# A change to a kernel

A Trainium2 kernel in raw Bass. Each change is traced through the code before it is run; then its result is given, and at the end why.

## The inputs

From the reference program:

~~~python
kernel_name = 'mk_vit_tower_d1_tok_img768_r4_dad0ba'
~~~

The reference program's inputs, by name, type and shape:

~~~text
x: float32 [16, 128, 192, 1]
L0_tok_dw_w: float32 [192, 1, 7, 1]
L0_tok_pw_w: float32 [192, 192]
L0_tok_pw_b: float32 [192]
L0_tok_ln_g: float32 [192]
L0_tok_ln_b: float32 [192]
L0_attn_W_attn: float32 [192, 576]
L0_attn_b_attn: float32 [576]
L0_attn_W_proj: float32 [192, 192]
L0_attn_b_proj: float32 [192]
L0_ffn_Wr: float32 [192, 8]
L0_ffn_w1: float32 [8, 192, 768]
L0_ffn_w3: float32 [8, 192, 768]
L0_ffn_w2: float32 [8, 768, 192]
L0_ffn_s1: float32 [192, 768]
L0_ffn_s3: float32 [192, 768]
L0_ffn_s2: float32 [768, 192]
~~~

## The kernel

This version passes the check below. Parts that the changes do not touch are left out, as marked.

~~~python
from contextlib import ExitStack
import concourse.bass as bass
from concourse import mybir
ALU = mybir.AluOpType
ACT = mybir.ActivationFunctionType
AX = mybir.AxisListType
F32 = mybir.dt.float32
F32R = mybir.dt.float32r
BF16 = mybir.dt.bfloat16
I32 = mybir.dt.int32
RADD = bass.bass_isa.ReduceOp.add
NB, L, D = 16, 128, 192
N = NB * L
DC = 96
DA, DB = 128, D - 128
DW = D + DB
HI_A, HI_LO_B, LO_A = range(3)
TAPS = 7
NH, HS = 12, 16
HG = 3
NG = NH // HG
NE, INNER = 8, 768
IC = INNER // 128
RW = DW + NE + 1
CAP = (N * 2 * 5 // 4) // NE
CT = CAP // 128
HALF = CAP // 2
GT = 4
GN = GT * L
NEG = -1.0e30
ACTIVE = range(-4, NB + 2)
FIRST, LAST = 2, 11
BITS = 30
class Tile:
    def __init__(self, const, reg=None):
        self.const, self.reg = const, reg
    def __add__(self, k):
        return Tile(self.const + k, self.reg)
    @property
    def v(self):
        return self.const if self.reg is None else self.reg * 2 + self.const
    @property
    def pair(self):
        return self.const // 2 if self.reg is None else self.reg + self.const // 2
    @property
    def parity(self):
        return self.const % 2
    def inside(self):
        return self.reg is not None or 0 <= self.const < NB
    def after(self, k):
        return self.reg is not None or self.const >= k
def vit_tower(nc, xT, dw, pwT, pw_b, ln_g, ln_b, wqkv, b_attn, wproj, b_proj, wr, w13, w2,
              s13, s2, out):
    with ExitStack() as ctx:
        def sb(name, shape, dt=F32, scope=ctx):
            return scope.enter_context(nc.sbuf_tensor(name, shape, dt))
        def ps(name, shape, dt=F32):
            return ctx.enter_context(nc.psum_tensor(name, shape, dt))
        def sem(name):
            return ctx.enter_context(nc.semaphore(name))
        slots_in = nc.dram_tensor("slots_in", [NE * CAP + 2 * N, RW], F32).ap()
        acc = nc.dram_tensor("acc", [1 + N + 2 * CAP, D], F32).ap()
# ... lines 63 to 67 left out
        H = sb("H", [128, NB, D])
# ... lines 69 to 74 left out
        RT = [rt[:, i] for i in range(8)]
        RS = [sb(f"rs{i}", [128, NB]) for i in range(4)]
# ... lines 77 to 101 left out
        def sa(name, shape, dt=F32):
            return sb(name, shape, dt, ctx_a)
        xb = sa("xb", [DC, 2, 2, L + TAPS - 1])
        dw_sb = sa("dw_sb", [DC, 2, TAPS])
        cv = sa("cv", [DC + 1, 2, 2, L])
        pw_sb = sa("pw_sb", [DC + 1, 2, D])
        g_bc = sa("g_bc", [128, D])
# ... lines 109 to 137 left out
        oT = sa("oT", [128, HG, L])
        hrow = sa("hrow", [128, D])
        xn2s = sa("xn2s", [128, DW])
        ctx_a.close()
        sgf = sb("sgf", [128, 2, 2, GN])
        sg, gf = sgf[:, 0], sgf[:, 1]
        lgT = sgf[0:NE].rearrange("p a b n -> p (a b n)")
        G = sb("G", [128, 2, IC, CAP], F32R)
        xgs = sb("xgs", [128, 2, 3, CAP], F32R)
        ys = sb("ys", [128, 2, CT, D])
        flat_xn2 = xn2[:].rearrange("p t d -> p (t d)")
        xg = flat_xn2[:, 0:2 * CT * RW].rearrange("p (q t d) -> p q t d", q=2, t=CT)
        bank_qv = ps("bank_qv", [128, 512])
        bank_k = ps("bank_k", [128, 512])
        bank_s = [ps(f"bank_s{g}", [128, 512]) for g in range(NG)]
        bank_o = ps("bank_o", [128, 512])
        bank_y = ps("bank_y", [128, 512])
        up_a, up_b = bank_s[0:2], bank_s[2:4]
        down = [bank_o, bank_y]
        turn = [bank_qv, bank_k]
        s_x = [sem("s_x0"), sem("s_x1")]
        s_dw = sem("s_dw")
        s_wa = sem("s_wa")
        s_bc = sem("s_bc")
        s_cst = sem("s_cst")
        s_cd = sem("s_cd")
        s_pc = sem("s_pc")
        s_conv = sem("s_conv")
        s_y = sem("s_y")
        s_ln = sem("s_ln")
        s_r1 = sem("s_r1")
        s_r2 = sem("s_r2")
        s_r3 = sem("s_r3")
        s_relu = sem("s_relu")
        s_h1b = sem("s_h1b")
        s_t1 = sem("s_t1")
        s_xnt = sem("s_xnt")
        s_k = sem("s_k")
        s_qvm = sem("s_qvm")
        s_qv = sem("s_qv")
        s_kt = sem("s_kt")
        s_kbd = sem("s_kbd")
        s_s = sem("s_s")
        s_max = sem("s_max")
        s_exp = sem("s_exp")
        s_rinv = sem("s_rinv")
        s_norm = sem("s_norm")
        s_ptm = sem("s_ptm")
        s_pt = sem("s_pt")
        s_pv = sem("s_pv")
        s_o = sem("s_o")
        s_proj = sem("s_proj")
        s_l3 = sem("s_l3")
        s_t2 = sem("s_t2")
        s_xn2t = sem("s_xn2t")
# ... lines 193 to 206 left out
        s_rex = sem("s_rex")
        s_thr = sem("s_thr")
        s_cnt = sem("s_cnt")
        s_tot = sem("s_tot")
        s_pre = sem("s_pre")
        s_ix = sem("s_ix")
        s_scat = sem("s_scat")
        s_sw = sem("s_sw")
        s_xg = [sem("s_xg0"), sem("s_xg1")]
        s_u = sem("s_u")
        s_silu = sem("s_silu")
        s_mul = sem("s_mul")
        s_d = sem("s_d")
        s_ye = sem("s_ye")
        s_xt = sem("s_xt")
        s_xte = sem("s_xte")
        s_xhi = sem("s_xhi")
        s_add = [sem("s_add0"), sem("s_add1")]
        s_info = sem("s_info")
        s_sh = sem("s_sh")
        s_y1 = sem("s_y1")
        s_unused = sem("s_unused")
        s_wt = sem("s_wt")
        s_base = sem("s_base")
        s_out = sem("s_out")
        N_ZERO = -(-NE * CAP * RW // 128 // (2 * CT * D))
        N_WA = 5
        FREE = 2
        ADDED = 16 * CT
        SH = NB // GT
        PLACE = 1
        HELP = PLACE + 1
        HI_AT = 3
        PIECES = 11
        EARLY = 5
        TURN_AT = ((0, 1), (2,), (3, 4), (), ())
        U_E0, D_E0 = SH * IC, SH * GT
        def search_at(grp, chunk=None, tile=None):
            if grp == 0:
                return tile is not None or chunk >= 2
            return grp == 1 and chunk is not None
        def steps(eng, body):
            for i in ACTIVE:
                if i < FIRST or i > LAST:
                    body(Tile(i))
                elif i == FIRST:
                    with eng.Fori(0, (LAST - FIRST + 1) // 2) as r:
                        body(Tile(FIRST, r))
                        body(Tile(FIRST + 1, r))
        block = ctx.enter_context(nc.Block())
        @block.sync
        def _(sp):
            def load_x(b):
                if b.after(2):
                    sp.wait_ge(s_conv, b.v * 14 - 14)
                sp.dma_start(xb[:, b.parity, :, :], xT[:, :, bass.ds(b.v, 1), :].rearrange(
                    "p c o n -> p c (o n)")).then_inc(s_x[b.parity], 16)
            load_x(Tile(0))
            sp.dma_start(dw_sb[:], dw).then_inc(s_dw, 16)
            load_x(Tile(1))
            sp.dma_start(pw_sb[0:DC], pwT).then_inc(s_wa, 16)
            sp.dma_start(pw_sb[DC:DC + 1, 1, :], pw_b).then_inc(s_wa, 16)
            sp.dma_start(g_bc[:], ln_g.partition_broadcast(128)).then_inc(s_bc, 16)
            sp.dma_start(b_bc[:], ln_b.partition_broadcast(128)).then_inc(s_bc, 16)
            sp.dma_start(wqkv_sb[0:DC], wqkv).then_inc(s_wa, 16)
            sp.dma_start(wqkv_sb[DC:DC + 1, 1, :], b_attn).then_inc(s_wa, 16)
            sp.dma_start(bproj_bc[:], b_proj.partition_broadcast(128)).then_inc(s_bc, 16)
            sp.dma_start(wproj_sb[:], wproj).then_inc(s_wa, 16)
            sp.dma_start(wr_raw[:, 0], wr[0:DA]).then_inc(s_sw, 16)
            for half in (wr_raw[0:DB, 1], wr_raw[DB:128, 1]):
                sp.dma_start(half, wr[DA:D]).then_inc(s_sw, 16)
            def load_w(gate_up, w_down, hi=None, low=None):
                if low is not None:
                    sp.wait_ge(s_hiw, hi)
                    sp.wait_ge(s_low, low(4))
                sp.dma_start(raw_a[:], gate_up[0:DA]).then_inc(s_raw[0], 16)
                if low is not None:
                    sp.wait_ge(s_low, low(8))
                sp.dma_start(raw_b[0:DB], gate_up[DA:D]).then_inc(s_raw[1], 16)
                sp.dma_start(raw_b[DB:128], gate_up[DA:D]).then_inc(s_raw[1], 16)
                if low is not None:
                    sp.wait_ge(s_low, low(PIECES))
                sp.dma_start(raw_2[:], w_down).then_inc(s_raw[2], 16)
# ... lines 290 to 292 left out
            def load_expert(e):
                load_w(w13[bass.ds(e.v, 1)].rearrange("o p w n -> p (o w) n"),
                       w2[bass.ds(e.v, 1)].rearrange("o p c n -> p (o c) n"),
                       e.v * 3 + 3, lambda n: e.v * PIECES + n)
# ... lines 297 to 306 left out
            def store_base(grp):
                sp.wait_ge(s_ye, GT * (grp + 1) + FREE)
                sp.dma_start(acc[1 + grp * GN:1 + (grp + 1) * GN, :].rearrange("(t p) d -> p t d", p=128),
                             H[:, grp * GT:(grp + 1) * GT, :]).then_inc(s_base, 16)
            for grp in range(HELP):
                store_base(grp)
            def load_xg(e):
                sp.dma_start(xg[:, e.parity], slots_in[bass.ds(e.v * CAP, CAP), :].rearrange(
                    "(t p) d -> p t d", p=128)).then_inc(s_xg[e.parity], 16)
            sp.wait_ge(s_scat, 16 * 2 * NB)
            load_xg(Tile(0))
# ... lines 318 to 320 left out
            def expert(e):
                sp.wait_ge(s_xt, e.v * CT + CT)
                sp.wait_ge(s_info, e.v * 3 + 3)
                load_xg(e + 2)
                load_expert(e + 2)
# ... lines 326 to 328 left out
            for p in range(2):
                sp.wait_ge(s_add[p], ADDED * (NE // 2) + 16)
            sp.dma_start(out.rearrange("b n d -> (b n) d"), acc[1:1 + N, :]).then_inc(s_out, 16)
            sp.wait_ge(s_out, 16)
        @block.gpsimd
        def _(pool):
# ... lines 335 to 371 left out
            def rsqrt(n, eps, done, b, stats):
                pool.wait_ge(s_l3 if n == 2 else s_ln, stats)
                g.tensor_tensor(ve[:, n], mv[:, n, 1:2], eps[:], ALU.add).then_inc(done, 1)
                pool.wait_ge(done, b.v * 2 + 1)
                g.tensor_tensor(rstd[:, n], ve[:, n], mhalf[:], ALU.pow).then_inc(done, 1)
            def split_lo(job, par, n):
                m, k = (n // 4, n % 4) if n < 8 else (2, n - 8)
                half, cols = k // 2, slice(k % 2 * (INNER // 2), (k % 2 + 1) * (INNER // 2))
                if m == 0:
                    lo, raw, hi = wa[:, par, 1, half, cols], raw_a[:, half, cols], wa[:, par, 0, half, cols]
                elif m == 1:
                    lo, raw, hi = wb_lo[:, par, half, cols], raw_b[0:DB, half, cols], wb_hi[0:DB, par, half, cols]
                else:
                    pair = slice(2 * k, 2 * k + 2)
                    lo, raw, hi = w2s[:, par, pair, 1], raw_2[:, pair], w2s[:, par, pair, 0]
                pool.wait_ge(s_hiw, job * 3 + (m + 1))
                g.tensor_tensor(lo, raw, hi.bitcast(F32), ALU.subtract).then_inc(s_low, 1)
            def g_lo(u, par, c, c0, n):
                pool.wait_ge(s_hi, u + 1)
                g.tensor_tensor(G[:, 1, c, c0:c0 + n], gf[:, par, 0:n], G[:, 0, c, c0:c0 + n].bitcast(F32),
                                ALU.subtract).then_inc(s_lo, 1)
            def norm(b, k):
                pool.wait_ge(s_rinv, b.v * NG + (k + 1))
                g.tensor_tensor(probs[:, k], probs[:, k],
                                rinv[:, HG * k:HG * (k + 1)].unsqueeze(2).to_broadcast([128, HG, L]),
                                ALU.mult).then_inc(s_norm, 1)
            def keys(b):
                pool.wait_ge(s_kt, b.v + 1)
                if b.after(1):
                    pool.wait_ge(s_s, b.v * NG)
                g.tensor_tensor(kbd[:, 1], kT[:, 1].unsqueeze(1).to_broadcast([DC, 6, L]),
                                headmask[:].unsqueeze(2).to_broadcast([DC, 6, L]), ALU.mult).then_inc(s_kbd, 1)
            def step(i):
                b = i
                if b.inside():
                    norm(b, 0)
                n = i + 2
                if n.inside():
                    rsqrt(0, eps1, s_r1, n, n.v * 7 + 2)
                if b.inside():
                    norm(b, 1)
                    norm(b, 2)
                    norm(b, 3)
                m = i + -1
                if m.inside():
                    rsqrt(2, eps2, s_r3, m, m.v * 5 + 3)
                if (i + 1).inside():
                    keys(i + 1)
                if n.inside():
                    rsqrt(1, eps2, s_r2, n, n.v * 7 + 6)
                if n.inside():
                    pool.wait_ge(s_relu, n.v + 1)
                    g.tensor_tensor(H[:, bass.ds(n.v, 1)].rearrange("p o d -> p (o d)"), h1[:], bproj_bc[:],
                                    ALU.add).then_inc(s_h1b, 1)
                if i.reg is None:
                    for n in {LAST + 2: (0, 1), LAST + 3: (2, 3), LAST + 4: (4, 5, 6, 7),
                              LAST + 5: (8, 9, 10)}.get(i.const, ()):
                        split_lo(0, 0, n)
# ... lines 430 to 434 left out
            for p in range(2):
                pool.dma_start(acc[1 + N + p * CAP:1 + N + (p + 1) * CAP, :].rearrange("(t p) d -> p t d", p=128),
                               ys[:, p]).then_inc(s_add[p], 16)
            done = 0
            def all_sums():
                nonlocal done
                done += 1
                pool.wait_ge(s_cnt, done)
                g.partition_all_reduce(tot[:].rearrange("p k e -> p (k e)"), cnt[:].rearrange("p k e -> p (k e)"),
                                       128, RADD).then_inc(s_tot, 1)
# ... lines 445 to 461 left out
            for j in range(2):
                pool.wait_ge(s_ix, j + 1)
                for t in range(NB):
                    pool.indirect_dma_start(slots_in, bass.IndirectOffsetOnAxis(ap=dst_i[:, j, t:t + 1], axis=0),
                                            xn2[:, t, :], None).then_inc(s_scat, 16)
            def rows_ready(e, t):
                if t == 1:
                    before = e.pair if e.parity == 0 else e.pair + 1
                    pool.wait_ge(s_add[1 - e.parity], before * ADDED + 16)
                pool.wait_ge(s_ye, e.v * CT + (D_E0 + t + 1 + FREE))
            def add_rows(e, t):
                pool.indirect_dma_start(acc, bass.IndirectOffsetOnAxis(ap=row_i[:, e.parity, t:t + 1], axis=0),
                                        ys[:, e.parity, t, :], None, compute_op=ALU.add,
                                        ).then_inc(s_add[e.parity], 16)
            def expert(e, more):
                for c in range(IC):
                    g_lo(e.v * (2 * IC) + (U_E0 + IC + c), c % 2, c, HALF, HALF)
                    if 1 <= c <= EARLY and more:
                        split_lo(e.v + 2, e.parity, c - 1)
                if more:
                    for n in range(EARLY, PIECES - CT + 1):
                        split_lo(e.v + 2, e.parity, n)
                for t in range(1, CT):
                    rows_ready(e, t)
                    if more:
                        split_lo(e.v + 2, e.parity, PIECES - CT + t)
                    if t == 1:
                        add_rows(e, 0)
                    add_rows(e, t)
            pool.wait_ge(s_base, 16 * SH)
            with pool.Fori(0, NE // 2 - 1) as r:
                expert(Tile(0, r), True)
                expert(Tile(1, r), True)
            expert(Tile(NE - 2), True)
            expert(Tile(NE - 1), False)
        @block.scalar
        def _(act):
            s = nc.scalar
            def exp(b, k):
                act.wait_ge(s_max, b.v * NG + (k + 1))
                if b.after(1):
                    act.wait_ge(s_ptm, b.v * NG + (k + 1 - NG))
                for h in range(HG):
                    c = HG * k + h
                    last = s.activation(probs[:, k, h], bank_s[k][:, h * L:(h + 1) * L], ACT.Exp,
                                        bias=nmax[:, c:c + 1], accum_out=rsum[:, c:c + 1])
                last.then_inc(s_exp, 1)
            def evac_qv(b):
                act.wait_ge(s_qvm, b.v + 1)
                if b.after(1):
                    act.wait_ge(s_s, b.v * NG)
                s.activation(qT[:].rearrange("p c n -> p (c n)"), bank_qv[0:DC, 0:2 * L], ACT.Copy,
                             scale=float(HS) ** -0.5).then_inc(s_qv, 1)
                if b.after(2):
                    act.wait_ge(s_pv, b.v - 1)
                s.activation(vs[:, b.parity, :, 0:HS], bank_qv[:, 2 * L:2 * L + D].rearrange(
                    "p (h d) -> p h d", h=NH), ACT.Copy).then_inc(s_qv, 1)
            def evac_k(b):
                act.wait_ge(s_k, b.v + 1)
                if b.after(1):
                    act.wait_ge(s_kbd, b.v * 2)
                s.activation(kT[:].rearrange("p c n -> p (c n)"), bank_k[0:DC, 0:2 * L], ACT.Copy).then_inc(s_kt, 1)
            def relu(b):
                act.wait_ge(s_ln, b.v * 7 + 4)
                if b.after(1):
                    act.wait_ge(s_h1b, b.v)
                s.activation(h1[:], un[:], ACT.Relu).then_inc(s_relu, 1)
            def evac_pt(b, k):
                act.wait_ge(s_ptm, b.v * NG + (k + 1))
                if b.after(1):
                    act.wait_ge(s_pv, b.v)
                s.activation(pT[:, HG * k:HG * (k + 1)].rearrange("p h n -> p (h n)"),
                             bank_s[k][:, 0:HG * L], ACT.Copy).then_inc(s_pt, 1)
            def evac_o(b):
                act.wait_ge(s_pv, b.v + 1)
                if b.after(1):
                    act.wait_ge(s_proj, b.v)
                s.activation(oT[:].rearrange("p h n -> p (h n)"), bank_o[:, 0:HG * L], ACT.Copy).then_inc(s_o, 1)
            def evac_t2(b):
                act.wait_ge(s_t2, b.v + 1)
                s.activation(xs[:, HI_A:HI_LO_B + 1, bass.ds(b.v * L, L)],
                             bank_k[:, 0:2 * L].rearrange("p (c n) -> p c n", c=2), ACT.Copy).then_inc(s_xn2t, 1)
            def copy_rows(b):
                act.wait_ge(s_l3, b.v * 5 + 5)
                s.activation(H[:, bass.ds(b.v, 1)].rearrange("p o d -> p (o d)"), hrow[:], ACT.Copy)
                s.activation(xn2[:, bass.ds(b.v, 1), 0:DW].rearrange("p o d -> p (o d)"), xn2s[:], ACT.Copy).then_inc(s_hc, 1)
            def evac_t1(b):
                act.wait_ge(s_t1, b.v + 1)
                if b.after(1):
                    act.wait_ge(s_qvm, b.v)
                s.activation(xnT[0:DC].rearrange("p c n -> p (c n)"), bank_qv[0:DC, 0:2 * L],
                             ACT.Copy).then_inc(s_xnt, 1)
            def step(i):
                if i.inside():
                    exp(i, 0)
                if (i + -2).inside():
                    evac_t2(i + -2)
                if (i + 1).inside():
                    evac_t1(i + 1)
                if i.inside():
                    for k in range(1, NG - 1):
                        exp(i, k)
                if (i + 1).inside():
                    evac_k(i + 1)
                if i.inside():
                    exp(i, NG - 1)
                if (i + 1).inside():
                    evac_qv(i + 1)
                if (i + 2).inside():
                    relu(i + 2)
                if i.inside():
                    for k in range(NG):
                        evac_pt(i, k)
                    evac_o(i)
                if (i + -1).inside():
                    copy_rows(i + -1)
                if i.reg is None and i.const == NB - 1:
                    for grp in range(SH - 1):
                        evac_logits(grp)
                if i.reg is None and LAST < i.const <= LAST + 3:
                    split_hi(0, 0, i.const - LAST - 1)
            def evac_logits(grp):
                act.wait_ge(s_lg, grp + 1)
                s.activation(lgT[:, grp * GN:(grp + 1) * GN], bank_s[grp][0:NE, 0:GN], ACT.Copy).then_inc(s_lgc, 1)
            def split_hi(job, par=0, n=None):
                for k, (hi, raw) in enumerate(((wa[:, par, 0], raw_a[:]), (wb_hi[:, par], raw_b[:]),
                                               (w2s[:, par, :, 0], raw_2[:]))):
                    if n is None or k == n:
                        loads = 32 if k == 1 else 16
                        act.wait_ge(s_raw[k], job * loads + loads)
                        s.activation(hi, raw, ACT.Copy).then_inc(s_hiw, 1)
            act.wait_ge(s_cd, 4)
            steps(act, step)
            evac_logits(SH - 1)
            act.wait_ge(s_rt, 2)
            s.activation(RT[1][:], RT[1][:], ACT.Exp).then_inc(s_rex, 1)
            def silu(u, u_par, n):
                act.wait_ge(s_u, u + 1)
                act.wait_ge(s_mul, u + 1)
                s.activation(sg[:, u_par, 0:n], up_a[u_par][:, 0:n], ACT.Silu).then_inc(s_silu, 1)
            def g_hi(u, par, c):
                act.wait_ge(s_mul, u + (FREE + 1))
                s.activation(G[:, 0, c, 0:GN], gf[:, par, 0:GN], ACT.Copy).then_inc(s_hi, 1)
            for grp in range(SH):
                for c in range(IC):
                    u = grp * IC + c
                    silu(u, c % 2, GN)
                    if grp < HELP and c >= 1:
                        g_hi(u - 1, (c - 1) % 2, c - 1)
                    if grp == 0 and 1 <= c < 4:
                        split_hi(1, 1, c - 1)
                if grp < HELP:
                    g_hi(grp * IC + IC - 1, (IC - 1) % 2, IC - 1)
            def expert(e, more):
                for hf in range(2):
                    for c in range(IC):
                        silu(e.v * (2 * IC) + (U_E0 + hf * IC + c), c % 2, HALF)
                        if hf == 0 and c == 3 and more:
                            act.wait_ge(s_d, e.v * CT + D_E0)
                        if HI_AT <= hf * IC + c < HI_AT + 3 and more:
                            split_hi(e.v + 2, e.parity, hf * IC + c - HI_AT)
                for t in range(CT):
                    if t == 0:
                        act.wait_ge(s_add[e.parity], e.pair * ADDED + 16)
                        act.wait_ge(s_info, e.v * 3 + 3)
                    act.wait_ge(s_d, e.v * CT + (D_E0 + t + 1))
                    s.activation(ys[:, e.parity, t, :], down[(e.const * CT + t) % 2][:, 0:D],
                                 ACT.Copy, scale=wslot[:, e.parity, t:t + 1]).then_inc(s_y1, 1)
            act.wait_ge(s_zero, 16 * N_ZERO)
            for p in range(2):
                act.wait_ge(s_add[p], 16)
            with act.Fori(0, NE // 2 - 1) as r:
                expert(Tile(0, r), True)
                expert(Tile(1, r), True)
            expert(Tile(NE - 2), True)
            expert(Tile(NE - 1), False)
        @block.tensor
        def _(pe):
            mm = nc.tensor.matmul
            def rows(c):
                return slice(0, DC + c)
            def pointwise(b):
                pe.wait_ge(s_conv, b.v * 14 + 14)
                if b.after(1):
                    pe.wait_ge(s_ln, b.v * 7 - 4)
                for c in range(2):
                    last = mm(bank_y[:, 0:D], cv[rows(c), b.parity, c], pw_sb[rows(c), c], start=c == 0, stop=c == 1)
                last.then_inc(s_y, 1)
            def turn_xn(b):
                pe.wait_ge(s_ln, b.v * 7 + 7)
                if b.after(1):
                    pe.wait_ge(s_qv, b.v * 2)
                for c in range(2):
                    last = nc.tensor.transpose(bank_qv[0:DC, c * L:(c + 1) * L], xn[:, c * DC:(c + 1) * DC], ident[:])
                last.then_inc(s_t1, 1)
            def qkv(b):
                pe.wait_ge(s_xnt, b.v + 1)
                if b.after(3):
                    pe.wait_ge(s_xlo, b.v * 2 - 4)
                if b.after(1):
                    pe.wait_ge(s_kt, b.v)
                for m in range(2):
                    for c in range(2):
                        last = mm(bank_k[0:DC, m * L:(m + 1) * L], wqkv_sb[rows(c), c, D + m * DC:D + (m + 1) * DC],
                                  xnT[rows(c), c], start=c == 0, stop=c == 1)
                last.then_inc(s_k, 1)
                for m in range(2):
                    for c in range(2):
                        mm(bank_qv[0:DC, m * L:(m + 1) * L], wqkv_sb[rows(c), c, m * DC:(m + 1) * DC],
                           xnT[rows(c), c], start=c == 0, stop=c == 1)
# ... lines 672 to 675 left out
            def scores(b, banks):
                if banks[0] == 0:
                    pe.wait_ge(s_qv, b.v * 2 + 1)
                    pe.wait_ge(s_kbd, b.v * 2 + 2)
                for k in banks:
                    if b.after(1):
                        pe.wait_ge(s_pt, b.v * NG + (k + 1 - NG))
                    m, h0 = k // 2, HG * (k % 2)
                    mm(bank_s[k][:, 0:HG * L], qT[:, m], kbd[:, m, h0:h0 + HG].rearrange("p h n -> p (h n)"),
                       start=True, stop=False)
                    mm(bank_s[k][:, 0:HG * L], identb[:], causal[:].rearrange("p h n -> p (h n)"),
                       start=False, stop=True).then_inc(s_s, 1)
            def turn_p(b):
                for k in range(NG):
                    pe.wait_ge(s_norm, b.v * NG + (k + 1))
                    for h in range(HG):
                        last = nc.tensor.transpose(bank_s[k][:, h * L:(h + 1) * L], probs[:, k, h], ident[:])
                    last.then_inc(s_ptm, 1)
            def pv(b):
                pe.wait_ge(s_qv, b.v * 2 + 2)
                pe.wait_ge(s_pt, b.v * NG + NG)
                if b.after(1):
                    pe.wait_ge(s_l3, b.v * 5 - 4)
                for h in range(NH):
                    j, q = h // 4, h % 4
                    last = mm(bank_o[32 * q:32 * q + 32, j * L:(j + 1) * L], vs[:, b.parity, h], pT[:, h],
                              start=True, stop=True)
                last.then_inc(s_pv, 1)
            def project(b):
                pe.wait_ge(s_o, b.v + 1)
                for j in range(HG):
                    last = mm(bank_o[:, 0:D], oT[:, j], wproj_sb[:, j], start=j == 0, stop=j == HG - 1)
                last.then_inc(s_proj, 1)
            def turn_xn2(b):
                pe.wait_ge(s_l3, b.v * 5 + 5)
                if b.reg is not None or b.const + 2 < NB:
                    pe.wait_ge(s_kt, b.v + 3)
                if b.after(1):
                    pe.wait_ge(s_xlo, b.v * 2)
                for c in range(2):
                    last = nc.tensor.transpose(bank_k[:, c * L:(c + 1) * L], xn2s[:, c * DA:(c + 1) * DA], ident[:])
                last.then_inc(s_t2, 1)
            def split_product(bank, w, x):
                hi_a, lo_a, hi_b, lo_b = w
                mm(bank, hi_a, x(HI_A), start=True, stop=False)
                mm(bank, hi_a, x(LO_A), start=False, stop=False)
                mm(bank, lo_a, x(HI_A), start=False, stop=False)
                mm(bank, hi_b, x(HI_LO_B), start=False, stop=False)
                return mm(bank, lo_b, x(HI_LO_B, DB), start=False, stop=True)
            def tokens(c0):
                return lambda part, rows=128: xs[0:rows, part, bass.ds(c0, GN)]
            def logits(grp):
                if grp == 0:
                    pe.wait_ge(s_wrs, 5)
                pe.wait_ge(s_xlo, 2 * GT * (grp + 1))
                split_product(bank_s[grp][:, 0:GN], (wr_sp[:, 0], wr_sp[:, 2], wr_sp[:, 1], wr_sp[0:DB, 3]),
                              tokens(GN * grp)).then_inc(s_lg, 1)
            def step(i):
                if i.inside():
                    scores(i, (0, 1))
                if (i + -2).inside():
                    turn_xn2(i + -2)
                if (i + 1).inside():
                    turn_xn(i + 1)
                if i.inside():
                    scores(i, (2, 3))
                if (i + -1).inside():
                    project(i + -1)
                if (i + 1).inside():
                    qkv(i + 1)
                if i.inside():
                    turn_p(i)
                if (i + 3).inside():
                    pointwise(i + 3)
                if i.inside():
                    pv(i)
                if i.reg is None and i.const == NB - 1:
                    for grp in range(SH - 1):
                        logits(grp)
# ... lines 755 to 763 left out
            def up(u, par, w, c, x, n):
                cs = slice(c * 128, (c + 1) * 128)
                pe.wait_ge(s_mul, u + 1)
                for k, bank in enumerate((up_a, up_b)):
                    last = split_product(bank[par][:, 0:n], (wa[:, w, 0, k, cs], wa[:, w, 1, k, cs],
                                                             wb_hi[:, w, k, cs], wb_lo[:, w, k, cs]), x)
                last.then_inc(s_u, 1)
            def down_tile(d, par, u_done, c0, w, fresh):
                pe.wait_ge(s_ye, d + 1)
                for c in range(IC):
                    if fresh:
                        pe.wait_ge(s_lo, u_done + (FREE + c + 1 - IC))
                    hi, lo = G[:, 0, c, c0:c0 + 128], G[:, 1, c, c0:c0 + 128]
                    mm(down[par][:, 0:2 * D], hi, w2s[:, w, c].rearrange("p h d -> p (h d)"), start=c == 0,
                       stop=False)
                    last = mm(down[par][:, 0:D], lo, w2s[:, w, c, 0], start=False, stop=c == IC - 1)
                last.then_inc(s_d, 1)
            def ranks(n):
                pe.wait_ge(s_pre, 2 * n + 1)
                m = RT[4 + n]
                mm(turn[1][:, 0:NB * NE], tri[:], m[:].rearrange("p t e -> p (t e)"), start=True, stop=True)
                mm(turn[1][:, 128:128 + NB * NE], ones[:], m[:].rearrange("p t e -> p (t e)"),
                   start=True, stop=True).then_inc(s_lgt, 1)
            def turn_slots(e, t):
                if t == 0:
                    pe.wait_ge(s_xg[e.parity], e.pair * 16 + 16)
                if e.reg is not None or e.const * CT + t >= 2:
                    pe.wait_ge(s_xte, e.v * CT + (t - 1))
                for c in range(2):
                    last = nc.tensor.transpose(turn[(e.const * CT + t) % 2][:, c * 128:(c + 1) * 128],
                                               xg[:, e.parity, t, c * DA:(c + 1) * DA], ident[:])
                last.then_inc(s_xt, 1)
            def shared(grp):
                for c in range(IC):
                    up(grp * IC + c, c % 2, 0, c, tokens(grp * GN), GN)
                for t in range(GT):
                    down_tile(grp * GT + t, t % 2, grp * IC + IC, t * 128, 0, t == 0)
                    if grp == PLACE and t < 2:
                        ranks(t)
                    if grp == SH - 1:
                        for n in TURN_AT[t]:
                            turn_slots(Tile(0), n)
# ... lines 806 to 808 left out
            def expert(e, more):
                p, w = e.parity, (e + 1).parity
                pe.wait_ge(s_low, e.v * PIECES + (PIECES + 8))
                pe.wait_ge(s_xte, e.v * CT + CT)
                for hf in range(2):
                    for c in range(IC):
                        up(e.v * (2 * IC) + (U_E0 + hf * IC + c), c % 2, w, c,
                           lambda part, rows=128: xgs[0:rows, p, part, hf * HALF:(hf + 1) * HALF], HALF)
                pe.wait_ge(s_low, e.v * PIECES + 2 * PIECES)
                for t in range(CT):
                    first = (t + 1) * 128 <= HALF
                    u_done = U_E0 + (IC if first else 2 * IC)
                    down_tile(e.v * CT + (D_E0 + t), (e.const * CT + t) % 2, e.v * (2 * IC) + u_done, t * 128, w,
                              t == (0 if first else HALF // 128))
                    if more:
                        for n in TURN_AT[t]:
                            turn_slots(e + 1, n)
            with pe.Fori(0, NE // 2 - 1) as r:
                expert(Tile(0, r), True)
                expert(Tile(1, r), True)
            expert(Tile(NE - 2), True)
            expert(Tile(NE - 1), False)
        @block.vector
        def _(dve):
            v = nc.vector
            v.memset(cv[DC:DC + 1, :, 1, :], 1.0).then_inc(s_cd, 1)
            v.memset(xnT[DC:DC + 1, 1, :], 1.0).then_inc(s_cd, 1)
            v.memset(vs[:], 0.0).then_inc(s_cd, 1)
            v.memset(wr_sp[:].bitcast(F32), 0.0).then_inc(s_wrs, 1)
            v.memset(thr[:], 0).then_inc(s_cd, 1)
            for k in range(3):
                v.memset(digit[:, k], (k + 1) << (BITS - 2)).then_inc(s_cd, 1)
            dve.wait_ge(s_dw, 16)
            dve.sem_inc(s_mul, FREE)
            dve.sem_inc(s_ye, FREE)
            def conv(b, part):
                taps = [range(0, 2), range(2, 4), range(4, 6), range(6, 7)][part]
                if part == 0:
                    dve.wait_ge(s_x[b.parity], b.pair * 16 + 16)
                    if b.after(2):
                        dve.wait_ge(s_y, b.v - 1)
                for k in taps:
                    for c in range(2):
                        acc, src = cv[0:DC, b.parity, c], xb[:, b.parity, c, k:k + L]
                        if k == 0:
                            v.tensor_scalar(acc, src, dw_sb[:, c, k:k + 1], None, ALU.mult).then_inc(s_conv, 1)
                        else:
                            dve.wait_ge(s_conv, b.v * 14 + (2 * k + c - 1))
                            v.scalar_tensor_tensor(acc, src, dw_sb[:, c, k:k + 1], acc, ALU.mult,
                                                   ALU.add).then_inc(s_conv, 1)
            def maxima(b, k):
                dve.wait_ge(s_s, b.v * NG + (k + 1))
                v.tensor_reduce(nmax[:, HG * k:HG * (k + 1)], bank_s[k][:, 0:HG * L].rearrange(
                    "p (h n) -> p h n", h=HG), AX.X, ALU.max, negate=True).then_inc(s_max, 1)
            def inverse(b, k):
                dve.wait_ge(s_exp, b.v * NG + (k + 1))
                if b.after(1):
                    dve.wait_ge(s_norm, b.v * NG + (k + 1 - NG))
                v.reciprocal(rinv[:, HG * k:HG * (k + 1)], rsum[:, HG * k:HG * (k + 1)]).then_inc(s_rinv, 1)
            def keys(b):
                dve.wait_ge(s_kt, b.v + 1)
                if b.after(1):
                    dve.wait_ge(s_s, b.v * NG)
                v.tensor_tensor(kbd[:, 0], kT[:, 0].unsqueeze(1).to_broadcast([DC, 6, L]),
                                headmask[:].unsqueeze(2).to_broadcast([DC, 6, L]), ALU.mult).then_inc(s_kbd, 1)
            def ln1_stats(b):
                dve.wait_ge(s_y, b.v + 1)
                v.bn_stats(st[:, 0], bank_y[:, 0:D]).then_inc(s_ln, 1)
                dve.wait_ge(s_ln, b.v * 7 + 1)
                if b.after(1):
                    dve.wait_ge(s_r1, b.v * 2)
                v.memset(carry[:, 0:1], 0.0)
                v.bn_aggr(mv[:, 0], st[:, 0]).then_inc(s_ln, 1)
                dve.wait_ge(s_ln, b.v * 7 + 2)
            def ln1_apply(b):
                v.scalar_tensor_tensor(tn[:], bank_y[:, 0:D], mv[:, 0, 0:1], g_bc[:], ALU.subtract,
                                       ALU.mult).then_inc(s_ln, 1)
                dve.wait_ge(s_ln, b.v * 7 + 3)
                dve.wait_ge(s_r1, b.v * 2 + 2)
                if b.after(1):
                    dve.wait_ge(s_relu, b.v)
                v.scalar_tensor_tensor(un[:], tn[:], rstd[:, 0], b_bc[:], ALU.mult, ALU.add).then_inc(s_ln, 1)
            def ln2_stats(b):
                dve.wait_ge(s_relu, b.v + 1)
                v.bn_stats(st[:, 1], h1[:]).then_inc(s_ln, 1)
                dve.wait_ge(s_ln, b.v * 7 + 5)
                if b.after(1):
                    dve.wait_ge(s_r2, b.v * 2)
                v.memset(carry[:, 1:2], 0.0)
                v.bn_aggr(mv[:, 1], st[:, 1]).then_inc(s_ln, 1)
                dve.wait_ge(s_ln, b.v * 7 + 6)
            def ln2_apply(b):
                dve.wait_ge(s_r2, b.v * 2 + 2)
                if b.after(1):
                    dve.wait_ge(s_t1, b.v)
                v.tensor_scalar(xn[:], h1[:], mv[:, 1, 0:1], rstd[:, 1], ALU.subtract, ALU.mult).then_inc(s_ln, 1)
            def split_wr():
                dve.wait_ge(s_sw, 48)
                dve.wait_ge(s_wrs, 1)
                v.tensor_copy(wr_sp[:, 0:2, 0:NE], wr_raw[:]).then_inc(s_wrs, 2)
                dve.wait_ge(s_wrs, 3)
                v.tensor_tensor(wr_sp[:, 2:4, 0:NE], wr_raw[:], wr_sp[:, 0:2, 0:NE].bitcast(F32),
                                ALU.subtract).then_inc(s_wrs, 2)
            def lo_rows(b):
                cols = bass.ds(b.v * L, L)
                dve.wait_ge(s_xn2t, b.v + 1)
                v.tensor_tensor(xs[:, LO_A, cols], bank_k[:, 0:L], xs[:, HI_A, cols].bitcast(F32),
                                ALU.subtract).then_inc(s_xlo, 1)
                v.tensor_tensor(xs[DB:128, HI_LO_B, cols], bank_k[DB:128, L:2 * L],
                                xs[DB:128, HI_LO_B, cols].bitcast(F32), ALU.subtract).then_inc(s_xlo, 1)
            def ln3(b):
                row = H[:, bass.ds(b.v, 1)].rearrange("p o d -> p (o d)")
                dve.wait_ge(s_proj, b.v + 1)
                dve.wait_ge(s_h1b, b.v + 1)
                if b.after(1):
                    dve.wait_ge(s_hc, b.v)
                v.tensor_tensor(hrow[:], bank_o[:, 0:D], row, ALU.add).then_inc(s_l3, 1)
                dve.wait_ge(s_l3, b.v * 5 + 1)
                v.bn_stats(st[:, 2], hrow[:]).then_inc(s_l3, 1)
                dve.wait_ge(s_l3, b.v * 5 + 2)
                v.memset(carry[:, 2:3], 0.0)
                v.bn_aggr(mv[:, 2], st[:, 2]).then_inc(s_l3, 1)
            def ln3_apply(b):
                dve.wait_ge(s_l3, b.v * 5 + 3)
                dve.wait_ge(s_r3, b.v * 2 + 2)
                if b.after(1):
                    dve.wait_ge(s_t2, b.v)
                for cols, src in ((slice(0, D), slice(0, D)), (slice(D, DW), slice(DA, D))):
                    v.tensor_scalar(xn2s[:, cols], hrow[:, src], mv[:, 2, 0:1], rstd[:, 2], ALU.subtract,
                                    ALU.mult).then_inc(s_l3, 1)
            def taps(x, parts):
                if x.inside():
                    for part in parts:
                        conv(x, part)
            def step(i):
                a, n, x, m = i, i + 2, i + 4, i + -1
                if i.reg is None and i.const == -2:
                    dve.wait_ge(s_cst, 1)
                    dve.wait_ge(s_bc, 16 * 3)
                    split_wr()
                if a.inside():
                    maxima(a, 0)
                taps(x, [0])
                if a.inside():
                    maxima(a, 1)
                taps(x, [1])
                if (i + -2).inside():
                    lo_rows(i + -2)
                if a.inside():
                    maxima(a, 2)
                    inverse(a, 0)
                    maxima(a, 3)
                    inverse(a, 1)
                if n.inside():
                    ln1_stats(n)
                if a.inside():
                    inverse(a, 2)
                if (i + 1).inside():
                    keys(i + 1)
                if n.inside():
                    ln1_apply(n)
                if a.inside():
                    inverse(a, 3)
                if m.inside():
                    ln3(m)
                if n.inside():
                    ln2_stats(n)
                taps(x, [2])
                taps(x, [3])
                if m.inside():
                    ln3_apply(m)
                if n.inside():
                    ln2_apply(n)
            steps(dve, step)
            chain = [0]
            def link(ins, k=1):
                chain[0] += 1
                ins.then_inc(s_rt, 1)
                dve.wait_ge(s_rt, chain[0])
            def wide(ap):
                return ap.unsqueeze(2).to_broadcast([128, NB, NE])
            def softmax():
                dve.wait_ge(s_lgt, 1)
                lg = turn[0][:, 0:NB * NE].rearrange("p (t e) -> p t e", e=NE)
                link(v.tensor_reduce(RS[0][:], lg, AX.X, ALU.max))
                link(v.tensor_tensor(RT[1][:], lg, wide(RS[0][:]), ALU.subtract))
                dve.wait_ge(s_rex, 1)
                link(v.tensor_reduce(RS[1][:], RT[1][:], AX.X, ALU.add))
                link(v.reciprocal(RS[2][:], RS[1][:]))
                link(v.tensor_tensor(RT[0][:], RT[1][:], wide(RS[2][:]), ALU.mult))
            def best(j):
                link(v.tensor_reduce(RS[j][:], RT[0][:], AX.X, ALU.max))
                link(v.tensor_tensor(RT[1][:], RT[0][:], wide(RS[j][:]), ALU.is_equal))
                link(v.tensor_tensor(RT[1][:], RT[1][:], edesc[:], ALU.mult))
                link(v.tensor_reduce(RS[2][:], RT[1][:], AX.X, ALU.max))
                link(v.tensor_tensor(oh[:, j], edesc[:], wide(RS[2][:]), ALU.is_equal))
            def first_choice():
                best(0)
                link(v.scalar_tensor_tensor(RT[0][:].rearrange("p t e -> p (t e)"),
                                            oh[:, 0].rearrange("p t e -> p (t e)"), -2.0,
                                            RT[0][:].rearrange("p t e -> p (t e)"), ALU.mult, ALU.add))
            def second_choice():
                best(1)
                link(v.tensor_tensor(RS[2][:], RS[0][:], RS[1][:], ALU.add))
                link(v.tensor_scalar(RS[2][:], RS[2][:], 1e-9, None, ALU.max))
                link(v.reciprocal(RS[3][:], RS[2][:]))
                for j in range(2):
                    link(v.tensor_tensor(wgt[:, j], RS[j][:], RS[3][:], ALU.mult))
                    link(v.tensor_tensor(RT[1 + j][:], oh[:, j], wide(wgt[:, j]), ALU.mult))
                link(v.tensor_tensor(RT[3][:], oh[:, 0], oh[:, 1], ALU.add))
# ... lines 1019 to 1023 left out
            def over(ap):
                return ap.unsqueeze(1).to_broadcast([128, NB, NE])
            def search_count():
# ... lines 1027 to 1032 left out
                v.tensor_tensor(above[:], score[:].unsqueeze(1).to_broadcast([128, 3, NB, NE]),
                                cand[:].bitcast(F32).unsqueeze(2).to_broadcast([128, 3, NB, NE]),
                                ALU.is_ge).then_inc(s_thr, 1)
                v.tensor_scalar(digit[:], digit[:], 2, None, ALU.logical_shift_right).then_inc(s_thr, 1)
                dve.wait_ge(s_thr, w + 3)
                v.tensor_reduce(cnt[:], above[:].rearrange("p k t e -> p k e t"), AX.X, ALU.add).then_inc(s_cnt, 1)
            def search_take():
                k = len(searched) - 1
                w = 6 * k
                dve.wait_ge(s_tot, k + 1)
                v.tensor_scalar(reach[:], tot[:], float(CAP), None, ALU.is_ge).then_inc(s_thr, 1)
                dve.wait_ge(s_thr, w + 4)
                with nc.allow_low_precision("counts up to three"):
                    v.tensor_reduce(two[:], reach[:].rearrange("p k e -> p e k"), AX.X, ALU.add).then_inc(s_thr, 1)
                dve.wait_ge(s_thr, w + 5)
                v.scalar_tensor_tensor(thr[:], two[:], BITS - 2 - 2 * k, thr[:], ALU.logical_shift_left,
# ... lines 1049 to 1051 left out
            def gated(u, par, c, c0, n, hi=True, lo=False):
                dve.wait_ge(s_silu, u + 1)
                dve.wait_ge(s_lo, u + 1)
                v.tensor_tensor(gf[:, par, 0:n], sg[:, par, 0:n], up_b[par][:, 0:n], ALU.mult).then_inc(s_mul, 1)
                if hi:
                    dve.wait_ge(s_mul, u + (FREE + 1))
# ... lines 1058 to 1063 left out
            def add_shared(d, par, tile):
                dve.wait_ge(s_d, d + 1)
                row = H[:, tile]
                v.tensor_tensor(row, down[par][:, 0:D], row, ALU.add).then_inc(s_sh, 1)
                dve.wait_ge(s_sh, d + 1)
                v.tensor_tensor(row, down[par][:, D:2 * D], row, ALU.add).then_inc(s_ye, 1)
            def masks():
                t = thr[:].bitcast(F32)
                link(v.tensor_tensor(RT[3][:], score[:], over(t), ALU.is_gt))
                link(v.tensor_reduce(cnt[:, 0], RT[3][:].rearrange("p t e -> p e t"), AX.X, ALU.add))
                v.sem_inc(s_cnt, 1)
                v.tensor_tensor(RT[4][:], score[:], over(t), ALU.is_equal).then_inc(s_pre, 1)
# ... lines 1076 to 1087 left out
            def keep():
                ranks(0, RT[4], RT[1][:])
                dve.wait_ge(s_tot, BITS // 2 + 1)
                link(v.tensor_tensor(RT[1][:], RT[1][:], over(tot[:, 0]), ALU.add))
                link(v.tensor_scalar(RT[1][:], RT[1][:], float(CAP), None, ALU.is_lt))
                link(v.tensor_tensor(RT[1][:], RT[1][:], RT[4][:], ALU.mult))
                link(v.tensor_tensor(RT[5][:], RT[1][:], RT[3][:], ALU.add))
                v.sem_inc(s_pre, 2)
            def slots():
                ranks(1, RT[5], RT[1][:])
                link(v.tensor_tensor(RT[1][:], RT[1][:], ebase[:], ALU.add))
            def place(j):
                link(v.tensor_tensor(RT[2][:], oh[:, j], RT[1][:], ALU.mult))
                link(v.tensor_reduce(RS[0][:], RT[2][:], AX.X, ALU.add))
                link(v.tensor_tensor(RT[2][:], oh[:, j], RT[5][:], ALU.mult))
                link(v.tensor_reduce(RS[1][:], RT[2][:], AX.X, ALU.add))
                link(v.tensor_tensor(RS[0][:], RS[0][:], dump[:, j], ALU.subtract))
                link(v.tensor_tensor(RS[0][:], RS[0][:], RS[1][:], ALU.mult))
                link(v.tensor_tensor(dst_i[:, j], RS[0][:], dump[:, j], ALU.add))
                v.sem_inc(s_ix, 1)
            def slot_info(e):
                p = e.parity
                dve.wait_ge(s_xg[p], e.pair * 16 + 16)
                dve.wait_ge(s_add[p], e.pair * ADDED + 16)
                v.tensor_copy(wslot[:, p], xg[:, p, :, bass.ds(e.v + DW, 1)].rearrange(
                    "p t o -> p (t o)")).then_inc(s_info, 1)
                v.tensor_scalar(unused[:], xg[:, p, :, RW - 1], 0.0, None, ALU.is_equal).then_inc(s_info, 1)
                dve.wait_ge(s_info, e.v * 3 + 2)
                v.tensor_tensor(unused[:], unused[:], spare[:, p], ALU.mult).then_inc(s_unused, 1)
                dve.wait_ge(s_unused, e.v + 1)
                v.tensor_tensor(row_i[:, p], unused[:], xg[:, p, :, RW - 1], ALU.add).then_inc(s_info, 1)
            def turned(e, t):
                p, cols = e.parity, slice(t * 128, (t + 1) * 128)
                bank = turn[(e.const * CT + t) % 2]
                dve.wait_ge(s_xt, e.v * CT + (t + 1))
                v.tensor_copy(xgs[:, p, HI_A:HI_LO_B + 1, cols],
                              bank[:, 0:256].rearrange("p (c n) -> p c n", c=2)).then_inc(s_xhi, 1)
                dve.wait_ge(s_xhi, e.v * CT + (t + 1))
                v.tensor_tensor(xgs[:, p, LO_A, cols], bank[:, 0:128], xgs[:, p, HI_A, cols].bitcast(F32), ALU.subtract)
                v.tensor_tensor(xgs[DB:128, p, HI_LO_B, cols], bank[DB:128, 128:256],
                                xgs[DB:128, p, HI_LO_B, cols].bitcast(F32), ALU.subtract).then_inc(s_xte, 1)
# ... lines 1129 to 1159 left out
            def expert(e, more):
# ... lines 1161 to 1163 left out
                for t in range(CT):
                    row = ys[:, e.parity, t, :]
                    dve.wait_ge(s_y1, e.v * CT + (t + 1))
                    v.scalar_tensor_tensor(row, down[(e.const * CT + t) % 2][:, D:2 * D],
                                           wslot[:, e.parity, t:t + 1], row, ALU.mult, ALU.add).then_inc(s_ye, 1)
                    if more:
                        for n in TURN_AT[t]:
# ... lines 1171 to 1179 left out
_OUT = (NB, L, D)
def kernel(x, L0_tok_dw_w, L0_tok_pw_w, L0_tok_pw_b, L0_tok_ln_g, L0_tok_ln_b, L0_attn_W_attn,
# ... lines 1182 to 1186 left out
    def chunks(w):
        w = np.asarray(w)
        return np.ascontiguousarray(np.moveaxis(w.reshape(w.shape[:-2] + (2, DC, w.shape[-1])), -3, -2))
    def inner(w):
        w = np.asarray(w)
        return np.ascontiguousarray(np.moveaxis(w.reshape(w.shape[:-2] + (IC, 128, w.shape[-1])), -3, -2))
# ... lines 1193 to 1214 left out
    ins = [nc.dram_tensor(n, a.shape, mybir.dt.from_np(a.dtype), kind="ExternalInput").ap() for n, a in arrays.items()]
    out = nc.dram_tensor("out", _OUT, F32, kind="ExternalOutput").ap()
# ... lines 1217 to 1220 left out
~~~

## The check

Each version is built for the chip and then run in the instruction-level simulator with its race detector on. The run must end, and the outputs must be finite and agree with the reference within bounds. A version can fail by a data race, a semaphore race, a deadlock, NaN or inf, wrong values, a read of memory that it has not written, or a refusal by the build. The simulator fills memory that was never written with NaN and refuses most reads of bytes that still belong to an earlier tile.

## Change 1, to the kernel above

~~~diff
--- before.py
+++ after.py
@@ -162,6 +162,7 @@
         s_cst = sem("s_cst")
         s_cd = sem("s_cd")
         s_pc = sem("s_pc")
+        s_tap0 = sem("s_tap0")
         s_conv = sem("s_conv")
         s_y = sem("s_y")
         s_ln = sem("s_ln")
@@ -231,6 +232,7 @@
         s_out = sem("s_out")
         N_ZERO = -(-NE * CAP * RW // 128 // (2 * CT * D))
         N_WA = 5
+        TAP_OPS = 2 * (TAPS - 1)
         FREE = 2
         ADDED = 16 * CT
         SH = NB // GT
@@ -258,7 +260,7 @@
         def _(sp):
             def load_x(b):
                 if b.after(2):
-                    sp.wait_ge(s_conv, b.v * 14 - 14)
+                    sp.wait_ge(s_conv, b.v * TAP_OPS - TAP_OPS)
                 sp.dma_start(xb[:, b.parity, :, :], xT[:, :, bass.ds(b.v, 1), :].rearrange(
                     "p c o n -> p c (o n)")).then_inc(s_x[b.parity], 16)
             load_x(Tile(0))
@@ -516,6 +518,13 @@
                     act.wait_ge(s_pv, b.v - 1)
                 s.activation(vs[:, b.parity, :, 0:HS], bank_qv[:, 2 * L:2 * L + D].rearrange(
                     "p (h d) -> p h d", h=NH), ACT.Copy).then_inc(s_qv, 1)
+            def first_tap(b):
+                act.wait_ge(s_x[b.parity], b.pair * 16 + 16)
+                if b.after(2):
+                    act.wait_ge(s_y, b.v - 1)
+                for c in range(2):
+                    s.activation(cv[0:DC, b.parity, c], xb[:, b.parity, c, 0:L], ACT.Copy,
+                                 scale=dw_sb[:, c, 0:1]).then_inc(s_tap0, 1)
             def evac_k(b):
                 act.wait_ge(s_k, b.v + 1)
                 if b.after(1):
@@ -575,6 +584,8 @@
                     evac_o(i)
                 if (i + -1).inside():
                     copy_rows(i + -1)
+                if (i + 5).inside():
+                    first_tap(i + 5)
                 if i.reg is None and i.const == NB - 1:
                     for grp in range(SH - 1):
                         evac_logits(grp)
@@ -591,6 +602,8 @@
                         act.wait_ge(s_raw[k], job * loads + loads)
                         s.activation(hi, raw, ACT.Copy).then_inc(s_hiw, 1)
             act.wait_ge(s_cd, 4)
+            act.wait_ge(s_dw, 16)
+            first_tap(Tile(0))
             steps(act, step)
             evac_logits(SH - 1)
             act.wait_ge(s_rt, 2)
@@ -641,7 +654,7 @@
             def rows(c):
                 return slice(0, DC + c)
             def pointwise(b):
-                pe.wait_ge(s_conv, b.v * 14 + 14)
+                pe.wait_ge(s_conv, b.v * TAP_OPS + TAP_OPS)
                 if b.after(1):
                     pe.wait_ge(s_ln, b.v * 7 - 4)
                 for c in range(2):
@@ -842,20 +855,15 @@
             dve.sem_inc(s_mul, FREE)
             dve.sem_inc(s_ye, FREE)
             def conv(b, part):
-                taps = [range(0, 2), range(2, 4), range(4, 6), range(6, 7)][part]
-                if part == 0:
-                    dve.wait_ge(s_x[b.parity], b.pair * 16 + 16)
-                    if b.after(2):
-                        dve.wait_ge(s_y, b.v - 1)
-                for k in taps:
+                for k in [range(1, 2), range(2, 4), range(4, 6), range(6, 7)][part]:
                     for c in range(2):
                         acc, src = cv[0:DC, b.parity, c], xb[:, b.parity, c, k:k + L]
-                        if k == 0:
-                            v.tensor_scalar(acc, src, dw_sb[:, c, k:k + 1], None, ALU.mult).then_inc(s_conv, 1)
+                        if k == 1:
+                            dve.wait_ge(s_tap0, b.v * 2 + (c + 1))
                         else:
-                            dve.wait_ge(s_conv, b.v * 14 + (2 * k + c - 1))
-                            v.scalar_tensor_tensor(acc, src, dw_sb[:, c, k:k + 1], acc, ALU.mult,
-                                                   ALU.add).then_inc(s_conv, 1)
+                            dve.wait_ge(s_conv, b.v * TAP_OPS + (2 * k + c - 3))
+                        v.scalar_tensor_tensor(acc, src, dw_sb[:, c, k:k + 1], acc, ALU.mult,
+                                               ALU.add).then_inc(s_conv, 1)
             def maxima(b, k):
                 dve.wait_ge(s_s, b.v * NG + (k + 1))
                 v.tensor_reduce(nmax[:, HG * k:HG * (k + 1)], bank_s[k][:, 0:HG * L].rearrange(
~~~

### Trace

1. The hunks in the diff's order.
   - A semaphore `s_tap0` is added, and a constant `TAP_OPS = 2 * (TAPS - 1)` = 12.
   - `load_x` waits on `s_conv` in units of 12 instead of 14.
   - ScalarE gains `first_tap(b)`: it waits `s_x`, and `s_y` from tile 2 on, then writes `cv[0:DC, par, c]` from `xb` times `dw_sb[:, c, 0:1]`, incrementing `s_tap0` twice.
   - ScalarE's `step(i)` calls `first_tap(i + 5)` under `if (i + 5).inside()`.
   - ScalarE's preamble waits `s_dw` and calls `first_tap(Tile(0))`.
   - `pointwise` waits `s_conv` in units of 12.
   - `conv` drops tap 0 and the waits on `s_x` and `s_y`; tap 1 waits on `s_tap0`, later taps on rebased `s_conv`.

2. Is the rebased `s_conv` count consistent? Per tile, `conv` issues taps 1..6 for two chunks, 12 increments. Tap k=2, c=0 waits `12b + 1`, which is tap 1 chunk 0 done. Tap k=2, c=1 waits `12b + 2`. Tap k=6, c=1 waits `12b + 10`, tap 5 chunk 1. `pointwise(b)` waits `12b + 12`. `load_x(b)` waits `12b - 12` = 12(b-1), meaning tiles 0 to b-2 complete, which is the last reader of that `xb` half. All counts fit.

3. The removed waits were `s_x[parity]` and `s_y >= b - 1` on VectorE. Does tap 1 still see loaded input and a free `cv` half? Its `dve.wait_ge(s_tap0, b.v * 2 + (c + 1))` is met only after ScalarE's tap 0 of that chunk, which itself follows `act.wait_ge(s_x[b.parity], ...)` and `act.wait_ge(s_y, b.v - 1)`. The order is carried through. For `load_x(b)` overwriting `xb`, tap 0 of tile b-2 precedes its tap 1, hence precedes the `s_conv` count. Covered as well.

4. Operands. `dw_sb[:, c, 0:1]` is a [96, 1] fp32 pointer scale, allowed for ACTIVATE; the Trainium skill lists scale as an immediate or a per-partition pointer. `xb` and `cv` are SBUF tensors starting at partition 0. `dw_sb` is loaded before use through `act.wait_ge(s_dw, 16)`. One more semaphore is small against the 256 on the core, of which some are reserved. Nothing illegal here.

5. Does the prologue make a cycle? `ACTIVE` starts at -4.
   - ScalarE does `first_tap(0)`, then step -4 does `first_tap(1)`; both need only the first two loads.
   - Step -3 does `first_tap(2)`: it needs `s_x[0] >= 32`, so `load_x(2)`, so `s_conv >= 12`, from VectorE step -4. It needs `s_y >= 1`, from PE's `pointwise(0)` in step -3, which waits only `s_conv >= 12`.
   - Step -2 does `first_tap(3)`: it needs `s_y >= 2`, `pointwise(1)`, which waits `s_ln >= 3`. That is `ln1_apply(0)` on VectorE step -2, after `conv(2)` parts 0 and 1, whose tap 0 was in ScalarE step -3.
   The prologue advances.

6. A middle trip, i = 5. ScalarE ends step 5 with `first_tap(10)`. It needs `s_y >= 9`, `pointwise(8)` in PE step 5, before `pv(5)`, which `evac_o(5)` already required. It needs `load_x(10)`, hence `conv(8)`, VectorE step 4. VectorE's next use is `conv(9)` in step 5, whose tap 0 came from ScalarE step 4. No cycle.

7. The last loop trips. `steps` runs tiles `FIRST` = 2 to `LAST` = 11 in a `Fori(0, 5)`, with bodies `Tile(2, r)` and `Tile(3, r)`. In these the guard is `return self.reg is not None or 0 <= self.const < NB`, so `inside()` is always true when `reg` is set. The offset must therefore keep every looped tile below 16. VectorE's `x = i + 4` gives 11 + 4 = 15, the last tile. Does `i + 5` stay inside?
   - Body `Tile(3, r)` plus 5 is `Tile(8, r)`; at r = 4 its `v` is 2*4 + 8 = 16, one past the last tile.
   - Its `inside()` is true, so `first_tap` is emitted and runs for tile 16.

8. What does `first_tap(16)` wait for? Parity is 8 % 2 = 0. `pair` is `reg + const // 2` = 4 + 4 = 8. The line `act.wait_ge(s_x[b.parity], b.pair * 16 + 16)` asks `s_x[0] >= 144`.
   - The only printed increment of `s_x` is in `load_x`, 16 per tile. Even tiles 0, 2, ..., 14 are 8 loads, 128 in all.
   - The callers of `load_x` for later tiles are in left-out lines, unchanged by the diff. A load of tile 16 would slice `xT` at index 16 of 16, beyond the input, and the passing consumers stop at tile 15. So 144 cannot be supplied by a legitimate load.

9. Consequence. ScalarE stops in step 11, after `copy_rows(10)`. Step 12 on ScalarE never begins: `exp(12, 0)` never increments `s_exp`, so VectorE's `inverse(12, 0)` waits for `s_exp >= 49` and stops; Pool's `norm(12, 0)` waits on `s_rinv`, and PE's `turn_p(12)` on `s_norm`. SyncE's final wait for the `s_add` counts cannot be reached. Every engine stalls.

10. Could an earlier failure show first? The odd body reaches `Tile(7, r)` with v = 15 at r = 4, needing `s_x[1] >= 128`, eight odd loads, which is available. Each `s_x` half has one load outstanding, because the next load waits for a conv that follows the tap's wait; no ambiguous increments appear. `s_tap0` is incremented only by ScalarE, in order. The write of tap 0 into `cv` for tile b waits for `pointwise(b-2)` through `s_y >= b - 1`. No race is found before the stall.

11. Forecast. The handover of tap 0 is otherwise consistently ordered, but the lookahead of 5 exceeds what the looped range allows. The wait `s_x[0] >= 144` against a total of 128 is unmeetable on every schedule, so the run should hang with ScalarE in step 11.

Verdict before the run: it deadlocks (chance of passing: 3 in 100).

### Result

The version deadlocked.

~~~text
DeadlockException: Deadlock detected!
simulate(): machine quiescent with 16 timeline(s) still parked — deadlock:
  The program has branches, so an instruction said to be still to come may never run.
  Core 0: ACT is stuck at I-1429 (RegisterAlu, just before kernel.
~~~

## Trying a fix

Steps 7 and 8 found it: the message's stuck ACT fits `first_tap` at tile 16 awaiting 144 of 128. Lookahead must fall to 4, in the same ScalarE order, so the call moves to the head of `step`, replacing the preamble's.

~~~diff
--- before.py
+++ after.py
@@ -562,4 +562,6 @@
                              ACT.Copy).then_inc(s_xnt, 1)
             def step(i):
+                if (i + 4).inside():
+                    first_tap(i + 4)
                 if i.inside():
                     exp(i, 0)
@@ -585,6 +587,4 @@
                 if (i + -1).inside():
                     copy_rows(i + -1)
-                if (i + 5).inside():
-                    first_tap(i + 5)
                 if i.reg is None and i.const == NB - 1:
                     for grp in range(SH - 1):
@@ -604,5 +604,4 @@
             act.wait_ge(s_cd, 4)
             act.wait_ge(s_dw, 16)
-            first_tap(Tile(0))
             steps(act, step)
             evac_logits(SH - 1)
~~~

Steps -4 to 11 now issue tiles 0 to 15 once each; `Tile(7, r)` ends at 15 and asks `s_x[1]` for 128, which eight loads supply. Every tap keeps its place in ScalarE's order, just before `exp(i, 0)`, so the earlier steps advance as before. The remaining risk is a left-out line that still counts `s_conv` by 14, or a reuse of the `xb` and `cv` bytes that the hang hid. Chance of passing: 88 in 100.

The patched version passed the check.

The run confirms a lookahead of 4 with the call at the head of `step`; the patched version was not run on a chip. The patch cures the fault, keeps the handover of tap 0 and leaves ScalarE's order for tiles 0 to 15 unchanged. "Lookahead must fall to 4" is too strong: 5 would stay in range if the last loop trip were peeled. The runs did not test that form.

## Why change 1 failed

The guard protects nothing on looped tiles: `inside()` is true whenever `self.reg is not None`, so the last looped tile, `LAST`, plus the offset must stay below `NB`. The rule comes from the code. Before the change VectorE did tap 0 at `i + 4`, which kept it in range. A chip would hang too: the Trainium skill on hangs lists an unsatisfiable semaphore wait as a cause.

The trace in hindsight. The forecast was right, and steps 7 and 8 decided it.

Step 9 is false in two details. "VectorE's `inverse(12, 0)` waits for `s_exp >= 49` and stops": in step 12 `lo_rows(10)` comes earlier and waits `s_xn2t >= 11`, which needs ScalarE's `evac_t2(10)` in its own step 12. "PE's `turn_p(12)` on `s_norm`": `qkv(13)` comes earlier and waits `s_xnt >= 14`, which needs `evac_t1(13)`, also in ScalarE's step 12. Pool's `norm(12, 0)` is named rightly.

Step 10 misnames a body: `Tile(7, r)` is `Tile(2, r)` plus 5, so it comes from the even body, and the odd body reaches `Tile(8, r)`. The value 15 and the wait for 128 are right.

Step 8 rested partly on left-out callers of `load_x`; the deadlock on ACT and the pass of the patched version bear out its inference. The patched version, which keeps the handover of tap 0, passed with the race detector on, which bears out for the simulator that steps 3 and 10 were right to find no race.

To carry over. When work in a loop is given a larger lookahead and the range guard is always true for register tiles, compute the last looped tile plus the offset and compare the semaphore value it waits for with the total that is ever added.
